# A change to a kernel

A Trainium2 kernel in raw Bass. Each change is traced through the code before it is run; then its result is given, and at the end why.

## The inputs

From the reference program:

~~~python
kernel_name = 'mk_vit_tower_d1_tok_img768_r4_592249'
~~~

The reference program's inputs, by name, type and shape:

~~~text
x: float32 [8, 3, 64, 64]
L0_tok_W0: float32 [64, 48]
L0_tok_b0: float32 [64]
L0_tok_W1: float32 [64, 192]
L0_tok_b1: float32 [64]
L0_tok_W2: float32 [64, 768]
L0_tok_b2: float32 [64]
L0_tok_Wf: float32 [192, 192]
L0_tok_bf: float32 [192]
L0_tok_idx0: int32 [4096]
L0_tok_idx1: int32 [1024]
L0_tok_idx2: int32 [256]
L0_attn_W_qkv: float32 [192, 576]
L0_attn_W_out: float32 [192, 192]
L0_attn_b_out: float32 [192]
L0_ffn_norm_scale: float32 [192]
L0_ffn_gate_w: float32 [16, 192]
L0_ffn_gate_b: float32 [16]
L0_ffn_mlp1_w: float32 [16, 768, 192]
L0_ffn_mlp1_b: float32 [16, 768]
L0_ffn_mlp2_w: float32 [16, 192, 384]
L0_ffn_mlp2_b: float32 [16, 192]
~~~

## The kernel

This version passes the check below. Parts that the changes do not touch are left out, as marked.

~~~python
import numpy as np
import concourse.bass as bass
from concourse import mybir
from contextlib import ExitStack
F32 = mybir.dt.float32
F16 = mybir.dt.float16
I32 = mybir.dt.int32
U32 = mybir.dt.uint32
ALU = mybir.AluOpType
ACT = mybir.ActivationFunctionType
AX = mybir.AxisListType
P = 128
NB, NTOK, D = 8, 256, 192
NT = NB * NTOK // P
ROWS = NB * NTOK
D1 = D - P
EMB, GP, CH = 64, 16, 3
HD = 16
NH, NH0 = D // HD, P // HD
HW = HD + 1
ND0 = NH0 * HW
NDW = NH * HW
QW = 2 * P
NE, TOPK, HID = 16, 4, 384
QT = ROWS // P
TILES = ROWS * TOPK // P + NE - 1
STEPS = TILES
RING = 8
ROWC = D1 + 5
CAP = ROWS + P
HC = HID // P
ROWW = D + NE + 1
BUFS = 4
S1 = 2.0 ** 9
S2 = 2.0 ** 9
SA = 2.0 ** 9
SQ = 2.0 ** 9
LN_EPS, RMS_EPS, ATT_EPS = 1e-5, 1e-5, 1e-6
LIMIT, ALPHA = 7.0, 1.702
SIGMAX = float(1.0 / (1.0 + np.exp(-np.float64(LIMIT * ALPHA))))
MAGIC = 1597463007.0
def build(nc, x0, x1, x2, idx, w0t, w1t, w2t, wft, bcol, wqk, wo, gw, gb, m1a, m1c, m2, sraw,
          c32, c16, p1, p2, pads, out):
    with ExitStack() as ctx:
        def sb(name, shape, dt=F32):
            return ctx.enter_context(nc.sbuf_tensor(name, shape, dt))
        def sem(name):
            return ctx.enter_context(nc.semaphore(name))
        xs = nc.dram_tensor("xs", [NE * CAP + P, ROWW], F32, kind="Internal").ap()
        acc_odd = nc.dram_tensor("acc_odd", [ROWS + P, D], F32, kind="Internal").ap()
        W1s = sb("W1s", [P, NE, 4, 2 * HID], F16)
        W2s = sb("W2s", [P, NE, 2, HC * D], F16)
        C32 = sb("C32", [P, 128 + ND0 + 16 + 2 + NE])
        C16 = sb("C16", [P, 128 * 3 + ND0 + 2 * NE + P], F16)
        srow_raw = sb("srow_raw", [P, 4])
        srow = sb("srow", [P, 3])
        ident, bmask = C32[:, 0:128], C32[:, 128:128 + ND0]
        c0 = 128 + ND0
        iota16, pcol, offcol, capb = (C32[:, c0:c0 + NE], C32[:, c0 + 16:c0 + 17], C32[:, c0 + 17:c0 + 18],
                                      C32[:, c0 + 18:c0 + 18 + NE])
        ident16, ustrict, ones16 = C16[:, 0:128], C16[:, 128:256], C16[:, 256:384]
        den16 = C16[:, 384:384 + ND0]
        base16 = C16[:, 384 + ND0:384 + ND0 + 2 * NE]
        bcol16 = C16[0:ROWC, 384 + ND0 + 2 * NE:384 + ND0 + 2 * NE + P]
        idx_sb = sb("idx_sb", [P, 42 + NT], I32)
        WF0 = sb("WF0", [P, D])
        WF1 = sb("WF1", [D1 + 1, D])
        BC = sb("BC", [P, 2])
        WA = sb("WA", [P, 2 * (QW + 2 * D) + 2 * D])
        WQK = WA[:, 0:2 * (QW + 2 * D)].rearrange("p (k n) -> p k n", k=2)
        WO = WA[:, 2 * (QW + 2 * D):2 * (QW + 2 * D) + 2 * D].rearrange("p (k n) -> p k n", k=2)
        WQK16 = sb("WQK16", [P, 4, QW + 2 * D], F16)
        GW = sb("GW", [P, 2, NE])
        GS = sb("GS", [P, 2, NE])
        GS16 = sb("GS16", [P, 4, NE], F16)
        GB = sb("GB", [P, NE])
        lz = sb("lz", [P, D])
        h_all = sb("h_all", [P, NT, D])
        RW = 11136
        R = sb("R", [P, RW])
        mark = [0]
        def carve(shape, dt=F32, parts=P):
            n = 1
            for k in shape:
                n *= k
            words = n if dt != F16 else n // 2
            a = mark[0]
            mark[0] += words
            assert mark[0] <= RW, mark[0]
            v = R[0:parts, a:a + words]
            if dt != F32:
                v = v.bitcast(dt)
            if len(shape) == 1:
                return v
            names = "abcde"[:len(shape)]
            return v.rearrange("p (" + " ".join(names) + ") -> p " + " ".join(names),
                               **{names[k]: shape[k] for k in range(len(shape))})
        G = 2 * HID
# ... lines 99 to 112 left out
        o2 = carve([64])
        W0T = carve([64], parts=48)
        W1T = carve([2, 64], parts=96)
        W2T = carve([8, 64], parts=96)
        P1 = carve([256])
        P2 = carve([512])
        mark[0] = RW - 2 * ROWS
        assert mark[0] >= x2w + 1024 + 256 + 64 + 64 + 128 + 512 + 256 + 512
        CT0 = carve([ROWS])
        CT1 = carve([ROWS], parts=D1 + 1)
        B2r = CT0[:, 0:768].rearrange("p (b n) -> p b n", b=8)
        B1r = CT0[:, 768:1536].rearrange("p (b n) -> p b n", b=8)
        B0r = G2w.rearrange("p (k b n) -> p k b n", k=2, b=8)
        CT0v = CT0.rearrange("p (b k t) -> p b k t", b=8, k=2)
        def raw(e):
            if e < NE - 2:
                return W1r[:, e + 2, 0:G], W1r[0:ROWC, e + 2, G:2 * G], W2r[:, e + 2, :]
            if e == NE - 2:
                a = 2 * 2 * D
                return hw[:, a + 192:a + 192 + G], hw[0:ROWC, a + 192 + G:a + 192 + 2 * G], hw[:, a + 192 + 2 * G:a + 192 + 2 * G + HC * D]
            return G1w, raw_c15, raw_d15
# ... lines 134 to 138 left out
        nw2 = carve([2, 3, 4])
        hn, hr = carve([2, D]), carve([2, 2, 2 * D], F16)
        tail = mark[0]
        hnT = carve([2, 3, 256], F16)
        ek, rk, phk = carve([2, D]), carve([2, D]), carve([2, 2, D])
        vx = carve([2, 2, NDW])
        eq, rq, phq = carve([2 * 256]), carve([2 * 256]), carve([2, 256])
        kvm = carve([NDW])
        assert mark[0] <= RW - 2 * ROWS
        rowb = carve([BUFS, 2, ROWW])
        rows = rowb.rearrange("p s t n -> p (s t n)").bitcast(F16).rearrange("p (s t n) -> p s t n", s=BUFS, t=2)
        att, zz = carve([2, D]), carve([2, 2 * NH])
        attT = carve([2, 256])
        tp = carve([2, D])
        g_all = carve([NT, NE])
        tpT = WA[:, 0:768].bitcast(F16).rearrange("p (s c n) -> p s c n", s=2, c=3)
        oh = WA[:, 1024:1280].rearrange("p (s t k e) -> p s t k e", s=2, t=2, k=TOPK)
        mx8, ix8 = carve([2, 8]), carve([2, 8], U32)
        ixf, ew, es = carve([2, TOPK]), carve([2, 2, TOPK]), carve([2])
        ohw = carve([2, TOPK, NE])
        Mx, Mall = carve([NT, NE], F16), carve([NB, NE], F16)
        sl_i = carve([BUFS, 8], I32)
        mark[0] = tail
        cnt_i, cnt, tt_e = carve([NE], I32), carve([6, NE]), carve([6])
        mark[0] = 4 * D
        Ct, Cb = carve([2, 3, P], F16), carve([2, P], F16, parts=67)
        sg, lin, uu, av = (carve([2, HID]) for _ in range(4))
        ah, al = carve([2, HID], F16), carve([2, HID], F16)
        yv = carve([4, D])
        tab = sb("tab", [1, 2, P], I32)
        prow = sb("prow", [1, NE], I32)
        Grw = carve([RING * ROWW])
        Gr = Grw.bitcast(F16).rearrange("p (s n) -> p s n", s=RING)
        Gr32 = Grw.rearrange("p (s n) -> p s n", s=RING)
        pairs = [ctx.enter_context(nc.psum_tensor(f"pair{k}", [P, 2, 512], F32)) for k in range(4)]
        bank = [pairs[(k + 1) // 2 % 4][:, (k + 1) % 2, :] for k in range(8)]
        kvb = pairs[1]
        hntb = bank[0][:, 0:384].bitcast(F16)
        tptb = bank[7][:, 0:384].bitcast(F16)
        l1pair = [pairs[3], pairs[2]]
        l0bank = [bank[2], bank[7]]
        trs = [bank[0][:, 0:256].bitcast(F16), bank[7][:, 0:256].bitcast(F16)]
        s_c = sem("s_consts_loaded"); s_idx = sem("s_idx_loaded"); s_lw = sem("s_level_weights_loaded")
        s_aw = sem("s_attention_weights_loaded")
        s_raw = [sem(f"s_expert_loaded{e}") for e in range(NE)]
        s_dup = sem("s_high_tails_doubled")
        s_sr = sem("s_scales_ready"); s_hi = sem("s_high_parts"); s_lo = sem("s_low_parts");
        s_g2 = sem("s_level2_gathered"); s_g1 = sem("s_level1_gathered"); s_g0 = [sem(f"s_level0_gathered{k}") for k in range(2)]
        s_by = sem("s_by_batch"); s_x = sem("s_level_matmul"); s_xe = sem("s_level_copied_by_vector"); s_xa = sem("s_level_copied_by_scalar")
        s_ms = sem("s_constants_set")
        s_h = sem("s_h_matmul"); s_he = sem("s_h_copied")
        s_dv = sem("s_vector_chain")
        s_hn = sem("s_hn"); s_hh = sem("s_hn_high"); s_hr = sem("s_hn_rows"); s_hnt = sem("s_hn_transposed"); s_hnte = sem("s_hnT_copied")
        s_kv = sem("s_kv"); s_q = sem("s_q"); s_ke = sem("s_k_parts"); s_qe = sem("s_q_parts")
        s_phk = sem("s_phi_k"); s_phq = sem("s_phi_q")
        s_stt = sem("s_state"); s_kvm = sem("s_state_masked"); s_nd = sem("s_num_den"); s_atr = sem("s_att_rows"); s_att_t = sem("s_att_transposed")
        s_att = sem("s_attT_copied"); s_o = sem("s_attention_out"); s_h2 = sem("s_h2")
        s_tp = sem("s_tp"); s_th = sem("s_high_rows"); s_tpt = sem("s_tp_transposed"); s_tpte = sem("s_tpT_copied")
        s_ga = sem("s_gate"); s_row = sem("s_rows_ready")
        s_z = sem("s_zero_rows"); s_zd = sem("s_zeros_stored")
        s_mv = sem("s_second_statistics"); s_rr = sem("s_second_roots")
        s_gs = sem("s_gate_weights_scaled"); s_gc = sem("s_gates_copied"); s_ah = sem("s_attention_weights_high"); s_al = sem("s_attention_weights_low")
        s_nx = sem("s_top_negated"); s_ex = sem("s_top_exp"); s_cb = sem("s_comb_ready")
        s_mr = sem("s_members"); s_ma = sem("s_members_summed"); s_rp = sem("s_rank"); s_ru = sem("s_rank_used"); s_sl = sem("s_slots")
        s_idr = sem("s_row_numbers"); s_sct = [sem(f"s_rows_scattered{k}") for k in range(2)]
        s_cn = sem("s_counts"); s_pr = sem("s_pad_starts"); s_pad = sem("s_pads_stored")
        s_base = sem("s_base"); s_based = sem("s_base_stored")
        s_tabt = sem("s_table_columns"); s_tabp = sem("s_table_row"); s_tab = sem("s_table_ready")
        s_gr = [sem(f"s_tile_loaded{k}") for k in range(RING)]
        s_tr = sem("s_tile_transposed"); s_tc = sem("s_tile_copied"); s_l1 = sem("s_hidden"); s_sg = sem("s_sigmoid")
        s_lin = sem("s_linear_clipped"); s_u = sem("s_gated"); s_a = sem("s_a"); s_at = sem("s_a_transposed"); s_ahi = sem("s_a_high"); s_alo = sem("s_a_low")
        s_l2 = sem("s_y"); s_y = sem("s_y_weighted"); s_sc = [sem(f"s_scattered{k}") for k in range(2)]
        s_fin = sem("s_final")
        block = ctx.enter_context(nc.Block())
        def wait(eng, s, v):
            if v > 0:
                eng.wait_ge(s, v)
        NCONST = 3 * 16
        def store_pads(eng, experts):
            eng.wait_ge(s_pr, 1)
            for e in experts:
                a = eng.value_load(prow[0:1, e:e + 1], min_val=0, max_val=NE * CAP - P)
                eng.dma_start(xs[bass.ds(a, P), :], pads).then_inc(s_pad, 16)
        @block.sync
        def _(sp):
            sp.dma_start(idx_sb[:, :], idx).then_inc(s_idx, 16)
            sp.dma_start(C32[:, :], c32).then_inc(s_c, 16)
            sp.dma_start(C16[:, :], c16).then_inc(s_c, 16)
            sp.dma_start(srow_raw[:, :], sraw).then_inc(s_c, 16)
            def load_expert(e):
                a, c, d = raw(e)
                sp.dma_start(a, m1a[e, :, :]).then_inc(s_raw[e], 16)
                sp.dma_start(c[0:D1, :], m1c[e, 0:D1, :]).then_inc(s_raw[e], 16)
                sp.dma_start(c[D1:ROWC, :], m1c[e, D1:ROWC, :]).then_inc(s_raw[e], 16)
                sp.dma_start(d, m2[e, :, :]).then_inc(s_raw[e], 16)
            for e in range(NE - 3):
                load_expert(e)
            sp.dma_start(WQK, wqk.rearrange("(k p) n -> p k n", p=P)).then_inc(s_aw, 16)
            sp.dma_start(GW[:, :, :], gw.rearrange("(k p) n -> p k n", p=P)).then_inc(s_aw, 16)
            sp.dma_start(GB[:, :], gb).then_inc(s_aw, 16)
            sp.dma_start(WO[:, 0, :], wo[0:P, :]).then_inc(s_aw, 16)
            sp.dma_start(WO[0:D1 + 1, 1, :], wo[P:D + 1, :]).then_inc(s_aw, 16)
            load_expert(NE - 3)
            load_expert(NE - 2)
            sp.wait_ge(s_by, 2)
            sp.wait_ge(s_x, 6)
            load_expert(NE - 1)
            sp.wait_ge(s_lo, NE)
            sp.dma_start(W1s[D1:P, :, 2, :], W1s[0:D1, :, 2, :]).then_inc(s_dup, 16)
            sp.wait_ge(s_z, 1)
            for t in range(NT + 1):
                sp.dma_start(acc_odd[t * P:(t + 1) * P, :], lz[:, :]).then_inc(s_zd, 16)
            sp.dma_start(out[ROWS:ROWS + P, :], lz[:, :]).then_inc(s_zd, 16)
            sp.dma_start(xs[NE * CAP:NE * CAP + P, :], pads).then_inc(s_pad, 16)
            ov = out[0:ROWS, :].rearrange("(t p) n -> p t n", p=P)
            for b in range(NB):
                sp.wait_ge(s_base, b + 1)
                sp.dma_start(ov[:, 2 * b:2 * b + 2, :], h_all[:, 2 * b:2 * b + 2, :]).then_inc(s_based, 16)
            store_pads(sp, range(0, NE // 2))
            sp.wait_ge(s_tab, 1)
            sp.wait_ge(s_pad, 16 * (NE + 1))
            for k in range(2):
                sp.wait_ge(s_sct[k], 16 * 4 * NB)
            for t in range(STEPS):
                off = sp.value_load(tab[0:1, 1, t:t + 1], min_val=0, max_val=NE * CAP)
                if t >= RING:
                    sp.wait_ge(s_sc[t % 2], 16 * ((t - RING) // 2 + 1))
                sp.dma_start(Gr32[:, t % RING, :], xs[bass.ds(off, P), :]).then_inc(s_gr[t % RING], 16)
        @block.gpsimd
        def _(po):
            po.memset(lz[:, :], 0.0).then_inc(s_z, 1)
            po.wait_ge(s_z, 1)
            po.memset(CT1[D1:D1 + 1, :], 1.0).then_inc(s_ms, 1)
            po.wait_ge(s_ms, 1)
            po.wait_ge(s_idx, 16)
            def take(dst, src, col, s):
                po.indirect_dma_start(out=dst, out_offset=None, in_=src,
                                      in_offset=bass.IndirectOffsetOnAxis(ap=idx_sb[:, col:col + 1], axis=0)).then_inc(s, 16)
            for j in range(2):
                take(G2w[:, 384 * j:384 * (j + 1)], x2, 40 + j, s_g2)
            for j in range(8):
                take(G1w[:, 96 * j:96 * (j + 1)], x1, 32 + j, s_g1)
            for k in range(2):
                for j in range(16):
                    q = 16 * k + j
                    take(G0w[:, 24 * q:24 * (q + 1)], x0, q, s_g0[k])
            po.wait_ge(s_h, 1)
            po.wait_ge(s_lo, NE)
            po.memset(vx[:, :, :, :], 1.0).then_inc(s_ms, 1)
            po.wait_ge(s_ms, 2)
            po.wait_ge(s_h, NB)
            po.memset(attT[D1:D1 + 1, 1, :], 1.0).then_inc(s_ms, 1)
            po.wait_ge(s_ms, 3)
            po.memset(Mall[:, 0, :], 0.0).then_inc(s_ma, 1)
            for b in range(NB):
                q = b % BUFS
                po.wait_ge(s_sl, b + 1)
                po.tensor_copy(rowb[:, q, :, D + NE:D + NE + 1].bitcast(I32),
                               idx_sb[:, 42 + 2 * b:42 + 2 * b + 2].rearrange("p (t n) -> p t n", n=1)).then_inc(s_idr, 1)
                po.wait_ge(s_idr, b + 1)
                for j in range(2):
                    for k in range(TOPK):
                        n = TOPK * j + k
                        wait(po, s_sct[n % 2], 16 * (4 * b + n // 2))
                        po.indirect_dma_start(out=xs, out_offset=bass.IndirectOffsetOnAxis(ap=sl_i[:, q, n:n + 1], axis=0),
                                              in_=rowb[:, q, j, :], in_offset=None).then_inc(s_sct[n % 2], 16)
            po.wait_ge(s_tab, 1)
            for k in range(2):
                po.wait_ge(s_sct[k], 16 * 4 * NB)
            po.memset(Cb[D1:67, :, :], 1.0).then_inc(s_ms, 1)
            po.wait_ge(s_zd, 16 * (NT + 2))
            po.wait_ge(s_based, 16 * NB)
            for t in range(STEPS):
                po.wait_ge(s_y, t + 1)
                wait(po, s_sc[t % 2], 16 * (t // 2))
                li = Gr32[:, t % RING, D + NE:D + NE + 1].bitcast(I32)
                po.indirect_dma_start(out=(out, acc_odd)[t % 2], out_offset=bass.IndirectOffsetOnAxis(ap=li, axis=0),
                                      in_=yv[:, t % 4, :], in_offset=None, compute_op=ALU.add).then_inc(s_sc[t % 2], 16)
            for k in range(2):
                po.wait_ge(s_sc[k], 16 * ((STEPS + 1 - k) // 2))
            po.dma_start(out[0:ROWS, :], acc_odd[0:ROWS, :], accum_op=ALU.add, max_dma_last_dim=4096).then_inc(s_fin, 16)
            po.wait_ge(s_fin, 16)
        chain = {}
        def link(eng, ins):
            chain["n"] = chain.get("n", 0) + 1
            ins.then_inc(s_dv, 1)
            eng.wait_ge(s_dv, chain["n"])
        @block.vector
        def _(ve):
# ... lines 328 to 330 left out
            def low(e):
                a, c, d = raw(e)
                ve.wait_ge(s_hi, e + 1)
                ve.scalar_tensor_tensor(out=W1s[:, e, 1, :], in0=a, scalar=srow[:, 0:1],
                                        in1=W1s[:, e, 0, :], op0=ALU.mult, op1=ALU.subtract)
                ve.scalar_tensor_tensor(out=W1s[0:ROWC, e, 3, :], in0=c, scalar=srow[0:ROWC, 1:2],
                                        in1=W1s[0:ROWC, e, 2, :], op0=ALU.mult, op1=ALU.subtract)
                ve.scalar_tensor_tensor(out=W2s[:, e, 1, :], in0=d, scalar=S2,
                                        in1=W2s[:, e, 0, :], op0=ALU.mult, op1=ALU.subtract).then_inc(s_lo, 1)
            def copy_split(dst, k, n, h):
                ve.wait_ge(s_x, n)
                ve.tensor_copy(dst[:, :, 4 * k:4 * k + 4, :],
                               bank[k][0:96, :].rearrange("p (b h g) -> p h b g", b=4, h=h)).then_inc(s_xe, 1)
            def by_batch0(k):
                ve.wait_ge(s_by, 1)
                ve.wait_ge(s_g0[k], 16 * 16)
                ve.tensor_copy(B0r[:, k].rearrange("p b (j c) -> p j b c", j=16), G0[:, k]).then_inc(s_by, 1)
            def copy_x0(k):
                ve.wait_ge(s_x, 15 + 4 * k)
                ve.tensor_copy(X0T[:, 0, :], bank[0][0:48, :]).then_inc(s_xe, 1)
            def copy_level0(k):
                ve.wait_ge(s_x, 16 + 4 * k)
                ve.tensor_scalar(CT0v[0:EMB, 0:4, k, :], l0bank[0][0:EMB, :].rearrange("p (b t) -> p b t", b=4),
                                 BC[0:EMB, 0:1], None, ALU.add).then_inc(s_xe, 1)
# ... lines 355 to 398 left out
            def rsqrt(y, v, s0):
                link(ve, ve.tensor_scalar(y.bitcast(I32), v.bitcast(I32), -0.5, MAGIC, ALU.mult, ALU.add))
                for _ in range(3):
                    link(ve, ve.scalar_tensor_tensor(out=s0, in0=y, scalar=-0.5, in1=v, op0=ALU.mult, op1=ALU.mult))
                    link(ve, ve.tensor_tensor(s0, s0, y, ALU.mult))
                    link(ve, ve.scalar_tensor_tensor(out=y, in0=s0, scalar=1.5, in1=y, op0=ALU.add, op1=ALU.mult))
# ... lines 405 to 415 left out
            def normalise(b):
                p = b % 2
                wait(ve, s_hr, b)
                for j in range(2):
                    t = 2 * b + j
                    ins = ve.tensor_scalar(hn[:, j, :], h_all[:, t, :], mv[:, t, 0:1], rs1[:, t:t + 1],
                                           ALU.subtract, ALU.mult)
                ins.then_inc(s_hn, 1)
            def low_normal(b):
                p = b % 2
                ve.wait_ge(s_hh, b + 1)
                ve.tensor_tensor(hr[:, p, :, D:D + D1], hn[:, :, P:D], hr[:, p, :, P:D], ALU.subtract)
                ve.tensor_tensor(hr[:, p, :, D + D1:2 * D], hn[:, :, 0:P], hr[:, p, :, 0:P], ALU.subtract).then_inc(s_hr, 1)
            def phi_k(b):
                p = b % 2
                ve.wait_ge(s_ke, b + 1)
                wait(ve, s_stt, b - 1)
                ve.scalar_tensor_tensor(out=phk[:, p, :, :], in0=ek, scalar=1.0, in1=rk,
                                        op0=ALU.min, op1=ALU.add).then_inc(s_phk, 1)
            def phi_q(b):
                p = b % 2
                ve.wait_ge(s_qe, b + 1)
                wait(ve, s_nd, b)
                ve.scalar_tensor_tensor(out=phq.rearrange("p k n -> p (k n)"), in0=eq, scalar=1.0, in1=rq,
                                        op0=ALU.min, op1=ALU.add).then_inc(s_phq, 1)
            def mask_state(b):
                p = b % 2
                ve.wait_ge(s_stt, b + 1)
                wait(ve, s_nd, b)
                ve.tensor_tensor(kvm[:, 0:ND0], bank[4][:, 0:ND0], bmask, ALU.mult)
                ve.tensor_tensor(kvm[0:D1, ND0:NDW], bank[4][0:D1, ND0:NDW], bmask[0:D1, 0:NDW - ND0],
                                 ALU.mult).then_inc(s_kvm, 1)
# ... lines 448 to 484 left out
            def second_norm(b):
                p = b % 2
                ve.wait_ge(s_rr, b + 1)
                wait(ve, s_th, b)
                for j in range(2):
                    ins = ve.tensor_scalar(tp[:, j, :], h_all[:, 2 * b + j, :], mv2[:, 2 * b + j, 0:1],
                                           rr[:, p, 1, j:j + 1], ALU.subtract, ALU.mult)
                ins.then_inc(s_tp, 1)
            def low_rows(b):
                ve.wait_ge(s_th, b + 1)
                r2 = rows[:, b % BUFS, :, :]
                ve.tensor_tensor(r2[:, :, D:D + D1], tp[:, :, P:D], r2[:, :, P:D], ALU.subtract)
                ve.tensor_tensor(r2[:, :, D + D1:2 * D], tp[:, :, 0:P], r2[:, :, 0:P], ALU.subtract).then_inc(s_row, 1)
            def gates(b):
                ve.wait_ge(s_ga, b + 1)
                ve.scalar_tensor_tensor(out=g_all[:, 2 * b:2 * b + 2, :],
                                        in0=bank[7][:, 384:416].rearrange("p (t e) -> p t e", t=2), scalar=1.0 / SQ,
                                        in1=GB[:, :].rearrange("p (t e) -> p t e", t=1).broadcast_to([P, 2, NE]),
                                        op0=ALU.mult, op1=ALU.add).then_inc(s_gc, 1)
            full = [P, 2, TOPK, NE]
            def choose(b):
# ... lines 506 to 518 left out
                with nc.allow_low_precision(reason="sums of zeros and one one are exact"):
                    ve.tensor_reduce(Mx[:, 2 * b:2 * b + 2, :], oh[:, p].rearrange("p t k e -> p t e k"), AX.X,
                                     ALU.add).then_inc(s_mr, 1)
                if b < NB - 1:
# ... lines 523 to 527 left out
            def weights(b):
                p = b % 2
                ve.wait_ge(s_ex, b + 1)
                link(ve, ve.tensor_reduce(es[:, :], ew[:, p, :, :], AX.X, ALU.add))
                link(ve, ve.reciprocal(es[:, :], es[:, :]))
                link(ve, ve.scalar_tensor_tensor(out=ew[:, p, :, :], in0=ew[:, p, :, :], scalar=1.0 / (SA * S2),
                                                 in1=es[:, :].rearrange("p (t k) -> p t k", k=1).broadcast_to([P, 2, TOPK]),
                                                 op0=ALU.mult, op1=ALU.mult))
                link(ve, ve.tensor_tensor(ohw[:, :, :, :], oh[:, p],
                                          ew[:, p, :, :].rearrange("p t (k e) -> p t k e", e=1).broadcast_to(full), ALU.mult))
                ve.tensor_reduce(rowb[:, b % BUFS, :, D:D + NE], ohw[:, :, :, :].rearrange("p t k e -> p t e k"), AX.X,
                                 ALU.add).then_inc(s_cb, 1)
                ve.wait_ge(s_cb, b + 1)
            def slots(b):
                p = b % 2
                ve.wait_ge(s_rp, b + 1)
                ranks = bank[5][:, 416:416 + 2 * NE].rearrange("p (t k e) -> p t k e", t=2, k=1).broadcast_to(full)
                ve.tensor_tensor(ohw[:, :, :, :], oh[:, p], ranks, ALU.mult).then_inc(s_ru, 1)
                ve.wait_ge(s_ru, b + 1)
                with nc.allow_low_precision(reason="whole numbers below 65536"):
                    ve.tensor_reduce(sl_i[:, b % BUFS, :].rearrange("p (t k) -> p t k", t=2), ohw[:, :, :, :], AX.X,
                                     ALU.add).then_inc(s_sl, 1)
                ve.wait_ge(s_sl, b + 1)
# ... lines 551 to 621 left out
            def gated(t):
                p = t % 2
                ve.wait_ge(s_l1, t + 1)
                ve.tensor_scalar(lin[:, p, :], bank[2 + 2 * p][:, 0:HID], (LIMIT + 1) * S1, (1 - LIMIT) * S1,
                                 ALU.min, ALU.max).then_inc(s_lin, 1)
                ve.wait_ge(s_sg, t + 1)
                ve.wait_ge(s_lin, t + 1)
                ve.scalar_tensor_tensor(out=uu[:, p, :], in0=bank[1 + 2 * p][:, 0:HID], scalar=LIMIT * S1,
                                        in1=lin[:, p, :], op0=ALU.min, op1=ALU.mult).then_inc(s_u, 1)
            def times_sigmoid(t):
                p = t % 2
                ve.wait_ge(s_u, t + 1)
                ve.scalar_tensor_tensor(out=av[:, p, :], in0=sg[:, p, :], scalar=SIGMAX, in1=uu[:, p, :],
                                        op0=ALU.min, op1=ALU.mult).then_inc(s_a, 1)
            def low_half(t):
                p = t % 2
                ve.wait_ge(s_ahi, t + 1)
                ve.scalar_tensor_tensor(out=al[:, p, :], in0=bank[6][:, 0:HID], scalar=SA / (S1 * S1),
                                        in1=ah[:, p, :], op0=ALU.mult, op1=ALU.subtract).then_inc(s_alo, 1)
# ... lines 641 to 648 left out
        def _(ac):
# ... lines 650 to 654 left out
            def high(e):
                a, c, d = raw(e)
                ac.wait_ge(s_raw[e], 64)
                wait(ac, s_lo, e - 1)
                ac.activation(W1s[:, e, 0, :], a, ACT.Copy, scale=srow[:, 0:1])
                ac.activation(W1s[0:ROWC, e, 2, :], c, ACT.Copy, scale=srow[0:ROWC, 2:3])
                ac.activation(W2s[:, e, 0, :], d, ACT.Copy, scale=S2).then_inc(s_hi, 1)
            def copy_level2(k):
                ac.wait_ge(s_x, 7 + k)
                ac.activation(CT1[0:EMB, 512 * k:512 * k + 512], bank[3 + k % 2][0:EMB, :], ACT.Identity,
                              bias=BC[0:EMB, 1:2]).then_inc(s_xa, 1)
            def copy_level1(k):
                ac.wait_ge(s_x, 11 + k)
                ac.activation(CT0[EMB:P, 512 * k:512 * k + 512].rearrange("p (j n) -> p j n", j=2),
                              l1pair[k % 2][EMB:P, :, 0:256], ACT.Identity, bias=BC[EMB:P, 0:1]).then_inc(s_xa, 1)
            def copy_x0(k):
                ac.wait_ge(s_x, 17 + 4 * k)
                ac.activation(X0T[:, 1, :], bank[1][0:48, :], ACT.Copy).then_inc(s_xa, 1)
            def copy_level0(k):
                ac.wait_ge(s_x, 18 + 4 * k)
                ac.activation(CT0v[0:EMB, 4:8, k, :], l0bank[1][0:EMB, :].rearrange("p (b t) -> p b t", b=4),
                              ACT.Identity, bias=BC[0:EMB, 0:1]).then_inc(s_xa, 1)
# ... lines 677 to 692 left out
            ac.wait_ge(s_aw, 16 * 5)
            ac.activation(WQK16[:, 0, :], WQK[:, 0, :], ACT.Copy, scale=SQ)
            ac.activation(WQK16[:, 2, :], WQK[:, 1, :], ACT.Copy, scale=SQ)
            ac.wait_ge(s_gs, 1)
            ac.activation(GS16[:, 0, :], GS[:, 0, :], ACT.Copy, scale=SQ)
            ac.activation(GS16[:, 2, :], GS[:, 1, :], ACT.Copy, scale=SQ).then_inc(s_ah, 1)
            high(13)
            high(14)
# ... lines 701 to 703 left out
            def copy_h(b):
                ac.wait_ge(s_h, b + 1)
                if b == 2:
                    ac.wait_ge(s_lo, NE - 1)
                ac.activation(h_all[:, 2 * b:2 * b + 2, :], bank[4 + b % 4][:, 0:2 * D].rearrange("p (t n) -> p t n", t=2),
                              ACT.Copy).then_inc(s_he, 1)
            def high_normal(b):
                p = b % 2
                ac.wait_ge(s_hn, b + 1)
                wait(ac, s_hnt, b - 1)
                ac.activation(hr[:, p, :, 0:D], hn, ACT.Copy).then_inc(s_hh, 1)
            def copy_hnT(b):
                p = b % 2
                ac.wait_ge(s_hnt, b + 1)
                wait(ac, s_q, b - 1)
                ac.activation(hnT[:, p, :, :].rearrange("p c n -> p (c n)"), hntb, ACT.Copy).then_inc(s_hnte, 1)
            def kv_parts(b):
                p = b % 2
                ac.wait_ge(s_kv, b + 1)
                wait(ac, s_phk, b)
                wait(ac, s_stt, b - 1)
                ac.activation(ek, kvb[:, :, 0:D], ACT.Exp, scale=1.0 / SQ)
                ac.activation(rk, kvb[:, :, 0:D], ACT.Relu, scale=1.0 / SQ)
                for j in range(2):
                    ins = ac.activation(vx[:, p, j, :].rearrange("p (h w) -> p h w", w=HW)[:, :, 0:HD],
                                        kvb[:, j, D:2 * D].rearrange("p (h d) -> p h d", d=HD), ACT.Copy, scale=1.0 / SQ)
                ins.then_inc(s_ke, 1)
            def q_parts(b):
                ac.wait_ge(s_q, b + 1)
                wait(ac, s_phq, b)
                ac.activation(eq, bank[3], ACT.Exp, scale=1.0 / SQ)
                ac.activation(rq, bank[3], ACT.Relu, scale=1.0 / SQ).then_inc(s_qe, 1)
            def copy_attT(b):
                ac.wait_ge(s_att_t, b + 1)
                wait(ac, s_o, b)
                ac.activation(attT[:, 0, :], bank[6][:, 0:256], ACT.Copy)
                ac.activation(attT[0:D1, 1, :], bank[6][0:D1, 256:512], ACT.Copy).then_inc(s_att, 1)
            def high_rows(b):
                p = b % 2
                ac.wait_ge(s_tp, b + 1)
                for k in range(2):
                    wait(ac, s_sct[k], 16 * 4 * (b - BUFS + 1))
                ac.activation(rows[:, b % BUFS, :, 0:D], tp, ACT.Copy).then_inc(s_th, 1)
            def copy_tpT(b):
                p = b % 2
                ac.wait_ge(s_tpt, b + 1)
                wait(ac, s_ga, b - 1)
                ac.activation(tpT[:, p, :, :].rearrange("p c n -> p (c n)"), tptb, ACT.Copy).then_inc(s_tpte, 1)
            def base(b):
                p = b % 2
                for j in range(2):
                    h = h_all[:, 2 * b + j, :]
                    ins = ac.activation(h, h, ACT.Identity, scale=nw2[:, p, 2, j:j + 1], bias=nw2[:, p, 1, j:j + 1])
                ins.then_inc(s_base, 1)
            def exp_top(b):
                ac.wait_ge(s_nx, b + 1)
                ac.activation(ew[:, b % 2, :, :], ew[:, b % 2, :, :], ACT.Exp).then_inc(s_ex, 1)
# ... lines 761 to 766 left out
            copy_hnT(0)
            ac.wait_ge(s_ms, 2)
            kv_parts(0)
            q_parts(0)
            ac.wait_ge(s_ms, 3)
            for s in range(NB):
                if s + 2 < NB:
# ... lines 774 to 786 left out
                    base(s - 1)
            copy_tpT(NB - 2)
            exp_top(NB - 3)
            high_rows(NB - 1)
            base(NB - 1)
            copy_tpT(NB - 1)
            exp_top(NB - 2)
            exp_top(NB - 1)
            store_pads(ac, range(NE // 2, NE))
            ac.wait_ge(s_ms, 4)
            def copy_tile(t):
                p = t % 2
                ac.wait_ge(s_tr, t + 1)
                ac.activation(Ct[:, p, :, :], trs[p][:, 0:384].rearrange("p (c t) -> p c t", c=3), ACT.Copy)
                ac.activation(Cb[0:D1, p, :], trs[p][0:D1, 128:256], ACT.Copy).then_inc(s_tc, 1)
            def sigmoid(t):
                p = t % 2
                ac.wait_ge(s_l1, t + 1)
                ac.activation(sg[:, p, :], bank[1 + 2 * p][:, 0:HID], ACT.Sigmoid, scale=ALPHA / S1).then_inc(s_sg, 1)
            def high_half(t):
                p = t % 2
                ac.wait_ge(s_at, t + 1)
                ac.activation(ah[:, p, :], bank[6][:, 0:HID], ACT.Copy, scale=SA / (S1 * S1)).then_inc(s_ahi, 1)
            def weighted(t):
                e = ac.value_load(tab[0:1, 0, t:t + 1], min_val=0, max_val=NE - 1)
                ac.wait_ge(s_l2, t + 1)
                if t >= 4:
                    ac.wait_ge(s_sc[t % 2], 16 * ((t - 4) // 2 + 1))
                ac.activation(yv[:, t % 4, :], bank[5][:, 0:D], ACT.Copy,
                              scale=Gr32[:, t % RING, bass.ds(e + D, 1)]).then_inc(s_y, 1)
            for t in range(-3, STEPS):
                if t + 3 < STEPS:
                    copy_tile(t + 3)
                if 0 <= t + 2 < STEPS:
                    sigmoid(t + 2)
                if 0 <= t + 1 < STEPS:
                    high_half(t + 1)
                if 0 <= t:
                    weighted(t)
        @block.tensor
        def _(pe):
            mm = pe.matmul
# ... lines 829 to 850 left out
            for k in range(4):
                wait(pe, s_xa, k - 1)
                g = slice(32 * k, 32 * k + 32)
                mm(bank[3 + k % 2][0:EMB, :], o2[g, :], P2[g, :], start=True, stop=True).then_inc(s_x, 1)
            pe.wait_ge(s_xe, 6)
            for k in range(4):
                pe.wait_ge(s_xa, 4 + max(k - 1, 0))
                for j in range(2):
                    g = slice(64 * j, 64 * j + 64)
                    ins = mm(l1pair[k % 2][EMB:P, j, 0:256], o1[g, k, :], P1[g, :], start=True, stop=True)
                ins.then_inc(s_x, 1)
            for k in range(2):
                pe.wait_ge(s_by, 3 + k)
                for q in range(2):
# ... lines 865 to 869 left out
                    else:
                        pe.wait_ge(s_xa, 9 + 2 * k)
                    mm(l0bank[q][0:EMB, :], W0T, X0T[:, q, :], start=True, stop=True).then_inc(s_x, 1)
            pe.wait_ge(s_xe, 10)
            pe.wait_ge(s_xa, 8)
# ... lines 875 to 884 left out
            def hn_transposes(b):
                p = b % 2
                pe.wait_ge(s_hr, b + 1)
                wait(pe, s_hnte, b)
                for j in range(2):
                    for c in range(3):
                        ins = pe.transpose(hntb[:, 256 * c + P * j:256 * c + P * (j + 1)],
                                           hr[:, p, j, P * c:P * (c + 1)], ident16)
                ins.then_inc(s_hnt, 1)
            def tp_transposes(b):
                p = b % 2
                pe.wait_ge(s_row, b + 1)
                wait(pe, s_gc, b)
                for j in range(2):
                    for c in range(3):
                        ins = pe.transpose(tptb[:, 256 * c + P * j:256 * c + P * (j + 1)],
                                           rows[:, b % BUFS, j, P * c:P * (c + 1)], ident16)
                ins.then_inc(s_tpt, 1)
            def kv(b):
                p = b % 2
# ... lines 905 to 951 left out
            def att_transposes(b):
                p = b % 2
                pe.wait_ge(s_atr, b + 1)
                wait(pe, s_h2, b)
                for j in range(2):
                    pe.transpose(bank[6][:, P * j:P * (j + 1)], att[:, j, 0:P], ident)
                    ins = pe.transpose(bank[6][0:D1, 256 + P * j:256 + P * (j + 1)], att[:, j, P:D], ident)
                ins.then_inc(s_att_t, 1)
            def project(b):
                p = b % 2
                pe.wait_ge(s_att, b + 1)
                for j in range(2):
                    t = slice(P * j, P * (j + 1))
                    o = bank[6][:, D * j:D * (j + 1)]
                    mm(o, attT[:, 0, t], WO[:, 0, :], start=True, stop=False)
                    ins = mm(o, attT[0:D1 + 1, 1, t], WO[0:D1 + 1, 1, :], start=False, stop=True)
                ins.then_inc(s_o, 1)
            def gate(b):
                p = b % 2
                pe.wait_ge(s_tpte, b + 1)
                for j in range(2):
                    t = slice(P * j, P * (j + 1))
# ... lines 974 to 980 left out
            def keep_busy(n):
                for _ in range(n):
                    mm(bank[1], ident16, W2s[:, 0, 0, 0:512], start=True, stop=True)
            def ranks(b):
# ... lines 985 to 990 left out
                for j in range(2):
                    mm(o[:, NE * j:NE * (j + 1)], ones16, Mall[:, b, :], start=False, stop=False)
                mm(o[:, NE:2 * NE], ones16, Mx[:, 2 * b, :], start=False, stop=True).then_inc(s_rp, 1)
            def counts():
                pe.wait_ge(s_mr, NB)
                pe.wait_ge(s_ma, 2 * NB - 1)
                pe.wait_ge(s_qe, NB)
                o = bank[3][:, 0:NE]
                mm(o, ones16, Mall[:, NB - 1, :], start=True, stop=False)
                mm(o, ones16, Mx[:, NT - 2, :], start=False, stop=False)
                mm(o, ones16, Mx[:, NT - 1, :], start=False, stop=True).then_inc(s_cn, 1)
            for b in range(6):
                embed(b)
# ... lines 1004 to 1041 left out
            ranks(NB - 1)
            keep_busy(8)
            pe.wait_ge(s_tabt, 1)
            for k in range(2):
                ins = mm(bank[2][0:1, P * k:P * (k + 1)], tt_e[:, 1 + k:2 + k], ident, start=True, stop=True)
            ins.then_inc(s_tabp, 1)
            keep_busy(40)
            pe.wait_ge(s_dup, 16)
            pe.wait_ge(s_tab, 1)
            def tile_transposes(t):
                pe.wait_ge(s_gr[t % RING], 16 * (t // RING + 1))
                wait(pe, s_tc, t - 1)
                for c in range(3):
                    ins = pe.transpose(trs[t % 2][:, P * c:P * (c + 1)], Gr[:, t % RING, P * c:P * (c + 1)], ident16)
                ins.then_inc(s_tr, 1)
            def expert(t):
                return bass.ds(pe.value_load(tab[0:1, 0, t:t + 1], min_val=0, max_val=NE - 1), 1)
            experts = {}
            def hidden(t):
                p = t % 2
                e = experts[t]
                pe.wait_ge(s_tc, t + 1)
                wait(pe, s_u, t - 1)
                for m in range(2):
                    o = bank[1 + m + 2 * p][:, 0:HID]
                    c = slice(HID * m, HID * (m + 1))
                    mm(o, Ct[:, p, 0, :], W1s[:, e, 0, c], start=True, stop=False)
                    mm(o, Ct[:, p, 2, :], W1s[:, e, 0, c], start=False, stop=False)
                    mm(o, Ct[:, p, 0, :], W1s[:, e, 1, c], start=False, stop=False)
                    mm(o, Ct[:, p, 1, :], W1s[:, e, 2, c], start=False, stop=False)
                    ins = mm(o, Cb[0:67, p, :], W1s[0:67, e, 3, c], start=False, stop=True)
                ins.then_inc(s_l1, 1)
            def hidden_transposes(t):
                pe.wait_ge(s_a, t + 1)
                wait(pe, s_alo, t)
                for m in range(HC):
                    ins = pe.transpose(bank[6][:, P * m:P * (m + 1)], av[:, t % 2, P * m:P * (m + 1)], ident)
                ins.then_inc(s_at, 1)
            def down(t):
                p = t % 2
                e = experts.pop(t)
                pe.wait_ge(s_alo, t + 1)
                wait(pe, s_y, t)
                k = 0
                for m in range(HC):
                    for a, w in ((ah, 0), (al, 0), (ah, 1)):
                        mm(bank[5][:, 0:D], a[:, p, P * m:P * (m + 1)], W2s[:, e, w, D * m:D * (m + 1)],
                           start=k == 0, stop=False)
                        k += 1
                mm(bank[5][:, 0:D], bcol16, W1s[0:ROWC, e, 3, 0:D], start=False, stop=True).then_inc(s_l2, 1)
            experts[0] = expert(0)
            for t in range(-3, STEPS):
                if t + 3 < STEPS:
                    tile_transposes(t + 3)
                if 0 <= t + 2 < STEPS:
                    hidden(t + 2)
                if 0 < t + 3 < STEPS:
                    experts[t + 3] = expert(t + 3)
                if 0 <= t + 1 < STEPS:
                    hidden_transposes(t + 1)
                if 0 <= t:
                    down(t)
def kernel(x, L0_tok_W0, L0_tok_b0, L0_tok_W1, L0_tok_b1, L0_tok_W2, L0_tok_b2, L0_tok_Wf, L0_tok_bf,
# ... lines 1105 to 1111 left out
    A = _np.asarray
# ... lines 1113 to 1118 left out
    i2 = A(L0_tok_idx2).reshape(16, 8, 2).transpose(1, 0, 2).reshape(128, 2)
    ids = _np.arange(ROWS, dtype=i0.dtype).reshape(NT, P).T
    idx = _np.concatenate([i0, i1, i2, ids], axis=1)
    wft = _np.concatenate([A(L0_tok_Wf).T, A(L0_tok_bf)[None]], axis=0)
# ... lines 1123 to 1150 left out
    c32[:, c0 + 18:c0 + 18 + NE] = CAP * _np.arange(NE)
    c16 = _np.zeros((P, 384 + ND0 + 2 * NE + P), _np.float16)
    c16[:, 0:128] = _np.eye(P)
    c16[:, 128:256] = r[:, None] < r[None, :]
# ... lines 1155 to 1162 left out
    def interpolation(n):
        pos = _np.clip((_np.arange(NTOK, dtype=f32) + f32(0.5)) * f32(n / NTOK) - f32(0.5), 0, n - 1)
        lo = _np.floor(pos).astype(_np.int32)
        hi = _np.minimum(lo + 1, n - 1)
        w = (pos - lo).astype(f32)
        m = _np.zeros((n, NTOK), f32)
        _np.add.at(m, (lo, _np.arange(NTOK)), 1 - w)
        _np.add.at(m, (hi, _np.arange(NTOK)), w)
        return m
    p1 = _np.tile(interpolation(64), (2, 1))
    m16 = interpolation(16)
    p2 = _np.zeros((P, 512), f32)
    for q in range(8):
        p2[16 * q:16 * q + 16, 256 * (q % 2):256 * (q % 2) + 256] = m16
    pads = _np.zeros((P, ROWW), f32)
    pads[:, D + NE] = (ROWS + r).astype(_np.int32).view(f32)
    arrays = {"x0": x0, "x1": x1, "x2": x2, "idx": idx, "w0t": A(L0_tok_W0).T, "w1t": A(L0_tok_W1).T,
              "w2t": A(L0_tok_W2).T, "wft": wft, "bcol": bcol, "wqk": wqk, "wo": wo,
              "gw": gw, "gb": gb, "m1a": m1[:, 0:P], "m1c": m1c, "m2": m2,
              "sraw": sraw, "c32": c32, "c16": c16, "p1": p1, "p2": p2, "pads": pads}
    arrays = {k: _np.ascontiguousarray(v) for k, v in arrays.items()}
    nc = _bacc.Bacc("TRN2", target_bir_lowering=False, num_devices=1)
    aps = {k: nc.dram_tensor(f"in_{k}", v.shape, _mybir.dt.from_np(v.dtype), kind="ExternalInput").ap()
           for k, v in arrays.items()}
    out = nc.dram_tensor("out", (ROWS + P, D), F32, kind="ExternalOutput").ap()
    build(nc, out=out, **aps)
    got = _run(nc, [{f"in_{k}": v for k, v in arrays.items()}], core_ids=[0])
    return got.results[0]["out"][0:ROWS].reshape(NB, NTOK, D)
~~~

## The check

Each version is built for the chip and then run in the instruction-level simulator with its race detector on. The run must end, and the outputs must be finite and agree with the reference within bounds. A version can fail by a data race, a semaphore race, a deadlock, NaN or inf, wrong values, a read of memory that it has not written, or a refusal by the build. The simulator fills memory that was never written with NaN and refuses most reads of bytes that still belong to an earlier tile. The race detector takes semaphore waits and drains, with what follows from them, as order. Queue order serves between TensorE's matmuls and transposes, except in the row-tile case below; on another engine it does not order a compute instruction's write after an earlier compute instruction's read, whatever the distance. It also counts as data races, when nothing orders them, two engines on one PSUM bank and 32-partition quadrant, reads included; two matmuls from different row tiles of one tiling mode into one bank and quadrant; and two Pool instructions in which different Q7 cores both read or both write the same 16 partitions, the cores being counted from each operand's start partition. A wait on an engine's compute instruction covers its earlier compute instructions. Most reads of SBUF or PSUM bytes last written under another tensor's name are refused, padding included.

## Change 1, to the kernel above

~~~diff
--- before.py
+++ after.py
@@ -26,10 +26,12 @@
 TILES = ROWS * TOPK // P + NE - 1
 STEPS = TILES
 RING = 8
+CRING = 4
 ROWC = D1 + 5
 CAP = ROWS + P
 HC = HID // P
-ROWW = D + NE + 1
+ROWW = 2 * P
+CW = D + D1 // 2 + 2
 BUFS = 4
 S1 = 2.0 ** 9
 S2 = 2.0 ** 9
@@ -161,15 +163,13 @@
         mark[0] = tail
         cnt_i, cnt, tt_e = carve([NE], I32), carve([6, NE]), carve([6])
         mark[0] = 4 * D
-        Ct, Cb = carve([2, 3, P], F16), carve([2, P], F16, parts=67)
+        Ct = carve([CRING, 4, P], F16)
         sg, lin, uu, av = (carve([2, HID]) for _ in range(4))
         ah, al = carve([2, HID], F16), carve([2, HID], F16)
         yv = carve([4, D])
         tab = sb("tab", [1, 2, P], I32)
         prow = sb("prow", [1, NE], I32)
-        Grw = carve([RING * ROWW])
-        Gr = Grw.bitcast(F16).rearrange("p (s n) -> p s n", s=RING)
-        Gr32 = Grw.rearrange("p (s n) -> p s n", s=RING)
+        Gw = carve([RING, NE + 1])
         pairs = [ctx.enter_context(nc.psum_tensor(f"pair{k}", [P, 2, 512], F32)) for k in range(4)]
         bank = [pairs[(k + 1) // 2 % 4][:, (k + 1) % 2, :] for k in range(8)]
         kvb = pairs[1]
@@ -177,7 +177,6 @@
         tptb = bank[7][:, 0:384].bitcast(F16)
         l1pair = [pairs[3], pairs[2]]
         l0bank = [bank[2], bank[7]]
-        trs = [bank[0][:, 0:256].bitcast(F16), bank[7][:, 0:256].bitcast(F16)]
         s_c = sem("s_consts_loaded"); s_idx = sem("s_idx_loaded"); s_lw = sem("s_level_weights_loaded")
         s_aw = sem("s_attention_weights_loaded")
         s_raw = [sem(f"s_expert_loaded{e}") for e in range(NE)]
@@ -193,7 +192,7 @@
         s_phk = sem("s_phi_k"); s_phq = sem("s_phi_q")
         s_stt = sem("s_state"); s_kvm = sem("s_state_masked"); s_nd = sem("s_num_den"); s_atr = sem("s_att_rows"); s_att_t = sem("s_att_transposed")
         s_att = sem("s_attT_copied"); s_o = sem("s_attention_out"); s_h2 = sem("s_h2")
-        s_tp = sem("s_tp"); s_th = sem("s_high_rows"); s_tpt = sem("s_tp_transposed"); s_tpte = sem("s_tpT_copied")
+        s_tp = sem("s_tp"); s_th = sem("s_high_rows"); s_tail = sem("s_high_tails"); s_tpt = sem("s_tp_transposed"); s_tpte = sem("s_tpT_copied")
         s_ga = sem("s_gate"); s_row = sem("s_rows_ready")
         s_z = sem("s_zero_rows"); s_zd = sem("s_zeros_stored")
         s_mv = sem("s_second_statistics"); s_rr = sem("s_second_roots")
@@ -205,7 +204,7 @@
         s_base = sem("s_base"); s_based = sem("s_base_stored")
         s_tabt = sem("s_table_columns"); s_tabp = sem("s_table_row"); s_tab = sem("s_table_ready")
         s_gr = [sem(f"s_tile_loaded{k}") for k in range(RING)]
-        s_tr = sem("s_tile_transposed"); s_tc = sem("s_tile_copied"); s_l1 = sem("s_hidden"); s_sg = sem("s_sigmoid")
+        s_ct = [sem(f"s_tile_transposed{k}") for k in range(CRING)]; s_l1 = sem("s_hidden"); s_sg = sem("s_sigmoid")
         s_lin = sem("s_linear_clipped"); s_u = sem("s_gated"); s_a = sem("s_a"); s_at = sem("s_a_transposed"); s_ahi = sem("s_a_high"); s_alo = sem("s_a_low")
         s_l2 = sem("s_y"); s_y = sem("s_y_weighted"); s_sc = [sem(f"s_scattered{k}") for k in range(2)]
         s_fin = sem("s_final")
@@ -263,7 +262,12 @@
                 off = sp.value_load(tab[0:1, 1, t:t + 1], min_val=0, max_val=NE * CAP)
                 if t >= RING:
                     sp.wait_ge(s_sc[t % 2], 16 * ((t - RING) // 2 + 1))
-                sp.dma_start(Gr32[:, t % RING, :], xs[bass.ds(off, P), :]).then_inc(s_gr[t % RING], 16)
+                sp.dma_start(Gw[:, t % RING, :], xs[bass.ds(off, P), CW:CW + NE + 1]).then_inc(s_gr[t % RING], 16)
+                if t >= CRING:
+                    sp.wait_ge(s_l1, t - CRING + 1)
+                for c in range(4):
+                    sp.dma_start(Ct[:, t % CRING, c, :], xs[bass.ds(off, P), D1 * c:D1 * (c + 1)].bitcast(F16),
+                                 transpose=True).then_inc(s_ct[t % CRING], 16)
         @block.gpsimd
         def _(po):
             po.memset(lz[:, :], 0.0).then_inc(s_z, 1)
@@ -289,11 +293,15 @@
             po.wait_ge(s_h, NB)
             po.memset(attT[D1:D1 + 1, 1, :], 1.0).then_inc(s_ms, 1)
             po.wait_ge(s_ms, 3)
+            po.memset(rowb[:, :, :, CW + NE + 1:ROWW], 0.0)
+            po.memset(rows[:, :, :, 2 * CW - 4:2 * CW], 1.0).then_inc(s_ms, 1)
+            po.wait_ge(s_ms, 4)
             po.memset(Mall[:, 0, :], 0.0).then_inc(s_ma, 1)
             for b in range(NB):
                 q = b % BUFS
                 po.wait_ge(s_sl, b + 1)
-                po.tensor_copy(rowb[:, q, :, D + NE:D + NE + 1].bitcast(I32),
+                po.wait_ge(s_tail, b + 1)
+                po.tensor_copy(rowb[:, q, :, CW + NE:CW + NE + 1].bitcast(I32),
                                idx_sb[:, 42 + 2 * b:42 + 2 * b + 2].rearrange("p (t n) -> p t n", n=1)).then_inc(s_idr, 1)
                 po.wait_ge(s_idr, b + 1)
                 for j in range(2):
@@ -305,13 +313,13 @@
             po.wait_ge(s_tab, 1)
             for k in range(2):
                 po.wait_ge(s_sct[k], 16 * 4 * NB)
-            po.memset(Cb[D1:67, :, :], 1.0).then_inc(s_ms, 1)
             po.wait_ge(s_zd, 16 * (NT + 2))
             po.wait_ge(s_based, 16 * NB)
             for t in range(STEPS):
                 po.wait_ge(s_y, t + 1)
+                po.wait_ge(s_gr[t % RING], 16 * (t // RING + 1))
                 wait(po, s_sc[t % 2], 16 * (t // 2))
-                li = Gr32[:, t % RING, D + NE:D + NE + 1].bitcast(I32)
+                li = Gw[:, t % RING, NE:NE + 1].bitcast(I32)
                 po.indirect_dma_start(out=(out, acc_odd)[t % 2], out_offset=bass.IndirectOffsetOnAxis(ap=li, axis=0),
                                       in_=yv[:, t % 4, :], in_offset=None, compute_op=ALU.add).then_inc(s_sc[t % 2], 16)
             for k in range(2):
@@ -535,7 +543,7 @@
                                                  op0=ALU.mult, op1=ALU.mult))
                 link(ve, ve.tensor_tensor(ohw[:, :, :, :], oh[:, p],
                                           ew[:, p, :, :].rearrange("p t (k e) -> p t k e", e=1).broadcast_to(full), ALU.mult))
-                ve.tensor_reduce(rowb[:, b % BUFS, :, D:D + NE], ohw[:, :, :, :].rearrange("p t k e -> p t e k"), AX.X,
+                ve.tensor_reduce(rowb[:, b % BUFS, :, CW:CW + NE], ohw[:, :, :, :].rearrange("p t k e -> p t e k"), AX.X,
                                  ALU.add).then_inc(s_cb, 1)
                 ve.wait_ge(s_cb, b + 1)
             def slots(b):
@@ -744,6 +752,7 @@
                 for k in range(2):
                     wait(ac, s_sct[k], 16 * 4 * (b - BUFS + 1))
                 ac.activation(rows[:, b % BUFS, :, 0:D], tp, ACT.Copy).then_inc(s_th, 1)
+                ac.activation(rows[:, b % BUFS, :, 2 * D:2 * D + D1], tp[:, :, P:D], ACT.Copy).then_inc(s_tail, 1)
             def copy_tpT(b):
                 p = b % 2
                 ac.wait_ge(s_tpt, b + 1)
@@ -793,12 +802,6 @@
             exp_top(NB - 2)
             exp_top(NB - 1)
             store_pads(ac, range(NE // 2, NE))
-            ac.wait_ge(s_ms, 4)
-            def copy_tile(t):
-                p = t % 2
-                ac.wait_ge(s_tr, t + 1)
-                ac.activation(Ct[:, p, :, :], trs[p][:, 0:384].rearrange("p (c t) -> p c t", c=3), ACT.Copy)
-                ac.activation(Cb[0:D1, p, :], trs[p][0:D1, 128:256], ACT.Copy).then_inc(s_tc, 1)
             def sigmoid(t):
                 p = t % 2
                 ac.wait_ge(s_l1, t + 1)
@@ -810,13 +813,12 @@
             def weighted(t):
                 e = ac.value_load(tab[0:1, 0, t:t + 1], min_val=0, max_val=NE - 1)
                 ac.wait_ge(s_l2, t + 1)
+                ac.wait_ge(s_gr[t % RING], 16 * (t // RING + 1))
                 if t >= 4:
                     ac.wait_ge(s_sc[t % 2], 16 * ((t - 4) // 2 + 1))
                 ac.activation(yv[:, t % 4, :], bank[5][:, 0:D], ACT.Copy,
-                              scale=Gr32[:, t % RING, bass.ds(e + D, 1)]).then_inc(s_y, 1)
+                              scale=Gw[:, t % RING, bass.ds(e, 1)]).then_inc(s_y, 1)
             for t in range(-3, STEPS):
-                if t + 3 < STEPS:
-                    copy_tile(t + 3)
                 if 0 <= t + 2 < STEPS:
                     sigmoid(t + 2)
                 if 0 <= t + 1 < STEPS:
@@ -1048,28 +1050,22 @@
             keep_busy(40)
             pe.wait_ge(s_dup, 16)
             pe.wait_ge(s_tab, 1)
-            def tile_transposes(t):
-                pe.wait_ge(s_gr[t % RING], 16 * (t // RING + 1))
-                wait(pe, s_tc, t - 1)
-                for c in range(3):
-                    ins = pe.transpose(trs[t % 2][:, P * c:P * (c + 1)], Gr[:, t % RING, P * c:P * (c + 1)], ident16)
-                ins.then_inc(s_tr, 1)
             def expert(t):
                 return bass.ds(pe.value_load(tab[0:1, 0, t:t + 1], min_val=0, max_val=NE - 1), 1)
             experts = {}
             def hidden(t):
                 p = t % 2
                 e = experts[t]
-                pe.wait_ge(s_tc, t + 1)
+                pe.wait_ge(s_ct[t % CRING], 64 * (t // CRING + 1))
                 wait(pe, s_u, t - 1)
                 for m in range(2):
                     o = bank[1 + m + 2 * p][:, 0:HID]
                     c = slice(HID * m, HID * (m + 1))
-                    mm(o, Ct[:, p, 0, :], W1s[:, e, 0, c], start=True, stop=False)
-                    mm(o, Ct[:, p, 2, :], W1s[:, e, 0, c], start=False, stop=False)
-                    mm(o, Ct[:, p, 0, :], W1s[:, e, 1, c], start=False, stop=False)
-                    mm(o, Ct[:, p, 1, :], W1s[:, e, 2, c], start=False, stop=False)
-                    ins = mm(o, Cb[0:67, p, :], W1s[0:67, e, 3, c], start=False, stop=True)
+                    mm(o, Ct[:, t % CRING, 0, :], W1s[:, e, 0, c], start=True, stop=False)
+                    mm(o, Ct[:, t % CRING, 2, :], W1s[:, e, 0, c], start=False, stop=False)
+                    mm(o, Ct[:, t % CRING, 0, :], W1s[:, e, 1, c], start=False, stop=False)
+                    mm(o, Ct[:, t % CRING, 1, :], W1s[:, e, 2, c], start=False, stop=False)
+                    ins = mm(o, Ct[0:67, t % CRING, 3, :], W1s[0:67, e, 3, c], start=False, stop=True)
                 ins.then_inc(s_l1, 1)
             def hidden_transposes(t):
                 pe.wait_ge(s_a, t + 1)
@@ -1091,8 +1087,6 @@
                 mm(bank[5][:, 0:D], bcol16, W1s[0:ROWC, e, 3, 0:D], start=False, stop=True).then_inc(s_l2, 1)
             experts[0] = expert(0)
             for t in range(-3, STEPS):
-                if t + 3 < STEPS:
-                    tile_transposes(t + 3)
                 if 0 <= t + 2 < STEPS:
                     hidden(t + 2)
                 if 0 < t + 3 < STEPS:
@@ -1175,7 +1169,8 @@
     for q in range(8):
         p2[16 * q:16 * q + 16, 256 * (q % 2):256 * (q % 2) + 256] = m16
     pads = _np.zeros((P, ROWW), f32)
-    pads[:, D + NE] = (ROWS + r).astype(_np.int32).view(f32)
+    pads.view(_np.float16)[:, 2 * CW - 4:2 * CW] = 1
+    pads[:, CW + NE] = (ROWS + r).astype(_np.int32).view(f32)
     arrays = {"x0": x0, "x1": x1, "x2": x2, "idx": idx, "w0t": A(L0_tok_W0).T, "w1t": A(L0_tok_W1).T,
               "w2t": A(L0_tok_W2).T, "wft": wft, "bcol": bcol, "wqk": wqk, "wo": wo,
               "gw": gw, "gb": gb, "m1a": m1[:, 0:P], "m1c": m1c, "m2": m2,
~~~

### Trace

1. The diff, hunk by hunk.
- Constants: `CRING = 4`, `ROWW` 209 → 256 words, `CW = 192 + 32 + 2 = 226`.
- Carving: `Ct` becomes `[4, 4, P]` F16, `Cb` goes, and `Grw` becomes `Gw` `[8, 17]`. `rowb` grows through `ROWW`.
- `trs` (banks 0 and 7) goes.
- Semaphores: `s_tail` and four `s_ct` are added; `s_tr` and `s_tc` go.
- SP: a 17-word load into `Gw`, then four transposing DMAs per tile.
- Pool: two memsets of `rowb`, waits on `s_tail` and `s_gr`, and the index word moves to `CW + NE`. The `Cb` memset goes.
- Vector: the gates go to words `CW:CW+NE`.
- Scalar: `high_rows` gains a second activation after `s_th`, `copy_tile` goes, and `weighted` reads `Gw`.
- TensorE: `tile_transposes` goes and `hidden` reads `Ct`.
- Host: `pads` gets ones and a moved index.

2. Row layout in fp16 elements. `rows[..., 0:D]` fills 0–191 with the high part. `low_rows` fills 192–255 (tail low) and 256–383 (main low). The new activation fills `2*D:2*D + D1` = 384–447, and the ones fill 448–451. Words 226–241 hold gates, 242 the index, and `CW + NE + 1:ROWW` = 243–255 zeros. Every word of 0–255 has a writer. Pad rows have the same layout.

3. Chunks. `D1 * c:D1 * (c + 1)` is 64 words, or 128 fp16. Chunk 0 is main high, 1 is tail high plus tail low, 2 is main low, and 3 is tail high, ones, then gate bits. `hidden` uses them in the same roles as before. `Ct[0:67, ..., 3, :]` takes 64 tail rows and three ones, as `Cb[0:67]` did. Gate bits start at row 68 and are not multiplied. The values agree.

4. Is the transpose legal? It is 2-byte, 128 by 128, from DRAM to SBUF, issued from SP. The Trainium skill's page on DMA asks for issue from SP or ACT, an SBUF destination, a 2-byte dtype, a partition dim that is a multiple of 16 and 32-byte alignment. Slots in `Ct` step by 256 bytes, and its offset in `R` is 3072 bytes, also a multiple of 32. The base of `R` depends on the allocator's padding, which is not shown, so a small build risk remains. All transposes are on SP, so there is only one transposing stream.

5. Space. The assert puts the start of `rowb` at or below 7040. `rowb` is 4·2·256 = 2048 words. Then come 384 + 48 + 512 + 384 + 256 + 16 + 16 + 8 + 16 + 2 + 128 + 128 + 64 + 32 = 1994. The end is at most 11082, under 11136. The last carving runs 768 + 1024 + 3072 + 768 + 768 + 136 = 6536. `R` itself does not grow.

6. Does the `rowb` memset meet readers of `CT0`/`CT1`? Pool has passed `po.wait_ge(s_h, NB)`, so all embed matmuls are done. `rowb` in other engines' hands: the scalar writes fp16 0–191 and 384–447, and the vector writes fp16 192–383 and words 226–241, all disjoint from 448–451 and 243–255. The two memsets are disjoint, and `s_ms` ≥ 4 covers both before the scatter. Nobody else now waits for 4. Closed.

7. `Ct` ring. For t = 0–3 there is no wait. At t = 4 SP waits `s_l1` ≥ 1, so `hidden(0)` has read slot 0. At the last tile, t = 78, it waits for 75, which is `hidden(74)` on the same slot 2. `hidden(t)` waits 64, 128 and so on. The next four DMAs of a slot are issued only after the matmuls behind the previous wait, so 64 cannot be met by mixed increments.

8. `Gw` ring. At t = 8 SP waits `s_sc[0]` ≥ 16, meaning scatter 0 has landed. That scatter followed `s_y` ≥ 1, hence the scalar read. Both new `s_gr` waits precede the next increment. SP at t needs only tiles t−4 and t−8, whose loads are already issued, so there is no cycle.

9. Old bytes under the late carving. `Ct` at words 768–1791 lies over early attention buffers. SP writes after `s_base` 8 (scalar past `base(7)`) and `s_tab`; the left-out code ends the vector and TensorE work on the table before that. `sg`, `lin`, `uu` and `av` are written after `s_l1`, which follows TensorE's wait on `s_tab`. No new conflict shows. Banks 0 and 7 simply fall idle.

10. Scatter source. Pool waits `s_sl` and `s_tail` ≥ b + 1 before it reads the row. Reuse at b = 4 is held by `wait(ac, s_sct[k], 16 * 4 * (b - BUFS + 1))` = 64, ahead of both activations. Closed.

11. The other side of the new activation reads `tp[:, :, P:D]`. Its order on the scalar queue is: `rows[..., 0:D]` from `tp` with `.then_inc(s_th, 1)`, then the tail from `tp` with `.then_inc(s_tail, 1)`. What holds the next write of `tp`? `tp` has one buffer, `carve([2, D])`. `second_norm(b)` writes it after `s_rr` ≥ b + 1 and `wait(ve, s_th, b)`. With b = 1, `s_th` ≥ 1 is met when the first activation of batch 0 ends, while the second may still be reading `tp[:, :, 128:192]`. No vector line printed waits on `s_tail`; only Pool does.

12. Can another edge cover it? Needed is a vector wait, before `second_norm(b)`, on something the scalar finished after the tail of b − 1. In the middle batches `phi_k`, `phi_q` and `low_normal` wait on scalar work for later batches and may serve. For b = 7 no later batch exists. The chain into `second_norm(7)` runs through `copy_attT(7)`. After the loop the scalar runs `copy_tpT(6)`, `exp_top(5)`, `high_rows(7)`; the loop body ends with `base(s - 1)`, so `high_rows(6)` and `copy_attT(7)` share iteration 7. If `copy_attT(7)` stands first, `s_att` does not cover the tail of batch 6.

13. A remaining cover would be `gates(6)` (through `copy_tpT(6)`) or `weights(5)` (through `exp_top(5)`) placed before `second_norm(7)` on the vector queue, or TensorE passing `gate(6)` before `project(7)`. Those loop orders are left out. The `s_rr` producer is also left out. The printed protection of `tp` against the scalar's reads is `s_th` alone, and it no longer covers both of them.

14. Ranking. The rings and space hold. A fault with a printed mechanism is the write-after-read on `tp`: vector `second_norm(b)` against the scalar's second read. It would be reported as a data race, possible rather than certain because the unseen loop order could close it. The alignment and form of the dynamic transposing DMA come second. Forecast: a data race on `tp`, with a substantial chance that an unseen edge orders it.

Verdict before the run: it fails with a data race (chance of passing: 42 in 100).

### Result

The version failed with a data race.

~~~text
RaceCondition: Single-core race (core 0)
WRITE(R) without proper synchronization with prior op READ(R) which is Activation instruction #197, but this WRITE is only synchronized with Activation instructions through #196.
Prior Instruction I-6790 : ACT Activation out=[dt.float16@R_set+14952:[[22272, 128], [512, 2], [1, 64]]] in=[dt.float32@R_set+9380:[[11136, 128], [192, 2], [1, 64]], 0, 1, 0] func=ActivationFunctionType.Copy  update:S[s_high_tails]++1
Current Instruction I-5599 : DVE TensorScalarPtr wait:S[s_high_rows]>=7 out=[dt.float32@R_set+9252:[[11136, 128], [1, 192]]] in=[dt.float32@h_all_set+2688:[[3072, 128], [1, 192]], dt.float32@R_set+156:[[11136, 128], [1, 1]], dt.float32@R_set+222:[[11136, 128], [1, 1]]] op0=AluOpType.subtract reverse0=False op1=AluOpType.mult reverse1=False apply_transpose=False is_tensor_scalar_addr=False is_scalar_tensor_tensor=False is_tensor_tensor_scan=False negate_second_output=False 
~~~

## Why change 1 failed

Another version passed the same check. Against the failing version (the hunks that bear on the fault; 2 others are left out):

~~~diff
--- before.py
+++ after.py
@@ -192,7 +193,7 @@
         s_phk = sem("s_phi_k"); s_phq = sem("s_phi_q")
         s_stt = sem("s_state"); s_kvm = sem("s_state_masked"); s_nd = sem("s_num_den"); s_atr = sem("s_att_rows"); s_att_t = sem("s_att_transposed")
         s_att = sem("s_attT_copied"); s_o = sem("s_attention_out"); s_h2 = sem("s_h2")
-        s_tp = sem("s_tp"); s_th = sem("s_high_rows"); s_tail = sem("s_high_tails"); s_tpt = sem("s_tp_transposed"); s_tpte = sem("s_tpT_copied")
+        s_tp = sem("s_tp"); s_th = sem("s_high_rows"); s_tpt = sem("s_tp_transposed"); s_tpte = sem("s_tpT_copied")
         s_ga = sem("s_gate"); s_row = sem("s_rows_ready")
         s_z = sem("s_zero_rows"); s_zd = sem("s_zeros_stored")
         s_mv = sem("s_second_statistics"); s_rr = sem("s_second_roots")
@@ -293,14 +294,14 @@
             po.wait_ge(s_h, NB)
             po.memset(attT[D1:D1 + 1, 1, :], 1.0).then_inc(s_ms, 1)
             po.wait_ge(s_ms, 3)
+            po.memset(rows[:, :, :, ONE + 4:2 * CW], 0.0)
             po.memset(rowb[:, :, :, CW + NE + 1:ROWW], 0.0)
-            po.memset(rows[:, :, :, 2 * CW - 4:2 * CW], 1.0).then_inc(s_ms, 1)
+            po.memset(rows[:, :, :, ONE:ONE + 4], 1.0).then_inc(s_ms, 1)
             po.wait_ge(s_ms, 4)
             po.memset(Mall[:, 0, :], 0.0).then_inc(s_ma, 1)
             for b in range(NB):
                 q = b % BUFS
                 po.wait_ge(s_sl, b + 1)
-                po.wait_ge(s_tail, b + 1)
                 po.tensor_copy(rowb[:, q, :, CW + NE:CW + NE + 1].bitcast(I32),
                                idx_sb[:, 42 + 2 * b:42 + 2 * b + 2].rearrange("p (t n) -> p t n", n=1)).then_inc(s_idr, 1)
                 po.wait_ge(s_idr, b + 1)
@@ -751,8 +752,8 @@
                 ac.wait_ge(s_tp, b + 1)
                 for k in range(2):
                     wait(ac, s_sct[k], 16 * 4 * (b - BUFS + 1))
+                ac.activation(rows[:, b % BUFS, :, 2 * D:2 * D + D1], tp[:, :, P:D], ACT.Copy)
                 ac.activation(rows[:, b % BUFS, :, 0:D], tp, ACT.Copy).then_inc(s_th, 1)
-                ac.activation(rows[:, b % BUFS, :, 2 * D:2 * D + D1], tp[:, :, P:D], ACT.Copy).then_inc(s_tail, 1)
             def copy_tpT(b):
                 p = b % 2
                 ac.wait_ge(s_tpt, b + 1)
~~~

`tp` has one buffer. In `high_rows` the scalar engine reads it twice: the copy to `rows[..., 0:D]` increments `s_th`, then the added copy reads `tp[:, :, P:D]` and increments `s_tail`. The vector engine's `second_norm(b)` overwrites `tp` after `wait(ve, s_th, b)`; only Pool waits on `s_tail`.

The message shows batch 7. The write reads `h_all` at word 2688 = 14 · 192, waits for `s_high_rows` >= 7 and writes R from word 9252. The unfinished read, Activation #197, starts at 9380 = 9252 + 128, the tail of batch 6. The vector is ordered only through #196, likely the copy that carries `s_th`. The deciding rule, stated by the check and the message, is that a wait on an engine's compute instruction covers it and that engine's earlier compute instructions, not a later one.

The repair issues the tail copy before the copy carrying `s_th`, and drops `s_tail` with Pool's wait. Its changed memsets, which place the ones by `ONE` and zero the elements after them, touch no access of `tp`. The reordering is a cure: `s_th` now stands behind both reads, and `low_rows` waits on it too. In the first kernel `s_th` sat on the last scalar read of `tp`.

A chip is exposed too: the Trainium skill's architecture page says engines run in parallel and unsynced access to the same memory is a real hazard. Whether the overlap would occur in time is not run.

The trace in hindsight. Step 11 decided it: `s_th` fires before the second read of `tp`, and no vector line waits on `s_tail`. Step 12 picked out batch 7 and the tail of batch 6, the pair in the message. Steps 12 and 13 rested on left-out loop orders and step 9 on left-out table code. The result settles the doubt of steps 12 and 13: no other edge covered that read for batch 7. The doubt of step 4 about the build is answered for the simulator check by the passing version, whose transposing DMAs are unchanged; the chip is not run.

To carry over. When a second read of a single-buffered tile is added after the instruction whose increment frees that tile, check which semaphore the next writer waits on. Test the last batch as well, where waits for later batches no longer help.
